# A change to a kernel

A Trainium2 kernel in Tile. Each change is traced through the code before it is run; then its result is given, and at the end why.

## The inputs

The reference program's inputs, by name, type and shape:

~~~text
x: float32 [8, 512, 256]
cond_256: float32 [8, 64]
L0_cond_attn_gamma_w: float32 [256, 64]
L0_cond_attn_beta_w: float32 [256, 64]
L0_cond_W_q: float32 [256, 256]
L0_cond_W_k: float32 [256, 256]
L0_cond_W_v: float32 [256, 256]
L0_cond_W_o: float32 [256, 256]
L0_cond_attn_alpha_w: float32 [256, 64]
L0_cond_ffn_gamma_w: float32 [256, 64]
L0_cond_ffn_beta_w: float32 [256, 64]
L0_cond_gate_w: float32 [1024, 256]
L0_cond_hidden_w: float32 [1024, 256]
L0_cond_out_w: float32 [256, 1024]
L0_cond_out_b: float32 [256]
L0_cond_ffn_alpha_w: float32 [256, 64]
L1_cond_weight: float32 [256]
L1_cond_bias: float32 [256]
L1_cond_lin_w: float32 [256, 64]
L1_cond_lin_b: float32 [256]
~~~

## The kernel

This version passes the check below.

~~~python
from contextlib import ExitStack
import numpy as np
import concourse.bacc as bacc
import concourse.bass as bass
import concourse.tile as tile
from concourse import mybir
from concourse._compat import with_exitstack
from concourse.bass_utils import run_bass_kernel_spmd
from concourse.masks import make_identity
F32 = mybir.dt.float32
F32R = mybir.dt.float32r
I32 = mybir.dt.int32
AF = mybir.ActivationFunctionType
ALU = mybir.AluOpType
AX = mybir.AxisListType
PSUM = bass.MemoryType.PSUM
P = 128
B, L, D = 8, 512, 256
H, DH = 16, 16
DP = 32
VB = 2 * DH + 2
DT = 64
DHID = 4 * D
NC = L // P
NCC = D // P
NF = DHID // P
NCH = 2 * B
L2 = L // 2
HS, KQ = 64, 59
EPS_RMS = 1e-6
EPS_LN = 1e-5
SCALE = 0.25
LEAD = 14
HTB = 4
EB = 5
ORDERED = {mybir.EngineType.PE}
@with_exitstack
def block_kernel(ctx: ExitStack, tc: tile.TileContext, a: dict, out: bass.AP):
    nc = tc.nc
    const = ctx.enter_context(tc.tile_pool(name="const", bufs=1))
    work = ctx.enter_context(tc.tile_pool(name="work", bufs=1))
    small = ctx.enter_context(tc.tile_pool(name="small", bufs=3))
    psum = ctx.enter_context(tc.tile_pool(name="psum", bufs=7, space=PSUM))
    avp = ctx.enter_context(tc.tile_pool(name="avp", bufs=1, space=PSUM))
    def bank(name):
        return psum.tile([P, L], F32, tag="bank", name=name)
    def raw_tile(shape, name):
        return work.tile(shape, F32, tag="hT", name=name, bufs=HTB)
    xn_of, x1_of = {}, {}
    rows_dma = []
    def load(dst, src):
        if rows_dma:
            with tc.issue_after(rows_dma[-1]):
                nc.sync.dma_start(out=dst, in_=src)
        else:
            nc.sync.dma_start(out=dst, in_=src)
    def load_xn(b):
        xn_of[b] = work.tile([P, NC, D], F32, tag="xn", name=f"xn{b}")
        load(xn_of[b], a["x"][b].rearrange("(p c) d -> p c d", c=NC))
    def load_x1(b):
        x1_of[b] = work.tile([P, NC, D], F32, tag="x1", name=f"x1_{b}", bufs=2)
        load(x1_of[b], a["x"][b].rearrange("(p c) d -> p c d", c=NC))
    load_xn(0)
    tT = const.tile([DT + 1, B], F32, name="tT")
    load(tT, a["tT"])
    conda = work.tile([DT + 1, 4 * D], F32, tag="e", name="conda", bufs=EB)
    load(conda, a["condw"][:, : 4 * D])
    condw = const.tile([DT + 1, 3 * D], F32, name="condw")
    wraw = {}
    def load_weight(n):
        wraw[n] = raw_tile([P, NCC, D], f"raw_{n}")
        load(wraw[n], a[n].rearrange("(c p) e -> p c e", p=P))
    for n in ("wq", "wk", "wv"):
        load_weight(n)
    gbT = const.tile([P, 4 * NCC, B], F32, name="gbT")
    NB = 4
    qk2 = [const.tile([P, 2, 2, L], F32R, name=f"qk2_{i}") for i in range(NB)]
    ident = const.tile([P, P], F32, name="ident")
    make_identity(nc, ident)
    for i, t in enumerate(qk2):
        engine = nc.vector if i < 2 else nc.gpsimd
        engine.memset(t[:, 0].bitcast(F32), 0.0)
        engine.memset(t[:, 1].bitcast(F32), 1.0)
    identr = const.tile([P, P], F32R, name="identr")
    nc.vector.tensor_copy(identr, ident)
    vaug = [const.tile([P, NC * H // 2 * VB + 1], F32, name=f"vaug{i}") for i in range(2)]
    for t in vaug:
        nc.gpsimd.memset(t, 1.0)
    def split(hi, lo, src, hi_engine, lo_engine):
        if hi_engine is nc.scalar:
            nc.scalar.copy(hi, src)
        else:
            hi_engine.tensor_copy(hi, src)
        lo_engine.tensor_tensor(lo, src, hi.bitcast(F32), ALU.subtract)
    def products(out, pairs):
        n = len(pairs)
        for i, (lh, ll, rh, rl) in enumerate(pairs):
            nc.tensor.matmul(out, lhsT=lh, rhs=rh, start=(i == 0), stop=False)
            nc.tensor.matmul(out, lhsT=lh, rhs=rl, start=False, stop=False)
            nc.tensor.matmul(out, lhsT=ll, rhs=rh, start=False, stop=(i == n - 1))
    def rsqrt(v, n, tag, engine):
        y = small.tile([P, n], I32, tag=f"y{tag}", name=f"y{tag}")
        t = small.tile([P, n], F32, tag=f"t{tag}", name=f"t{tag}")
        yf = y.bitcast(F32)
        nc.vector.tensor_scalar(y, v.bitcast(I32), -0.5, float(0x5F3759DF), ALU.mult, ALU.add)
        for _ in range(3):
            if engine is nc.vector:
                nc.vector.scalar_tensor_tensor(t, v, -0.5, yf, ALU.mult, ALU.mult)
                nc.vector.tensor_tensor(t, t, yf, ALU.mult)
                nc.vector.scalar_tensor_tensor(yf, t, 1.5, yf, ALU.add, ALU.mult)
            else:
                engine.tensor_tensor(t, v, yf, ALU.mult)
                engine.tensor_tensor(t, t, yf, ALU.mult)
                engine.tensor_scalar(t, t, -0.5, 1.5, ALU.mult, ALU.add)
                engine.tensor_tensor(yf, yf, t, ALU.mult)
        return yf
    def normed(dst, src, n, tag, engine):
        ss = small.tile([P, n], F32, tag=f"ss{tag}", name="ss")
        for c in range(n):
            sq = work.tile([P, D], F32, tag="sq", name="sq", bufs=1)
            nc.scalar.activation(sq, src[:, c, :], AF.Square, accum_out=ss[:, c : c + 1])
        v = small.tile([P, n], F32, tag=f"ms{tag}", name="ms")
        nc.vector.tensor_scalar(v, ss, 1.0 / D, EPS_RMS, ALU.mult, ALU.add)
        r = rsqrt(v, n, tag, engine)
        for c in range(n):
            nc.vector.tensor_scalar(dst[:, c, :], src[:, c, :], r[:, c : c + 1], None, ALU.mult)
    def transposed(xs, hi, lo, b, gb0, name, lo_engine):
        ps = bank(f"ps_t{name}").rearrange("p (k l) -> p k l", k=NCC)
        for cc in range(NCC):
            for c in range(2):
                nc.tensor.transpose(
                    ps[:, cc, c * P : (c + 1) * P], xs[:, c, cc * P : (cc + 1) * P], ident
                )
        for cc in range(NCC):
            gamma = gbT[:, gb0 + cc, b : b + 1]
            beta = gbT[:, gb0 + NCC + cc, b : b + 1]
            xf = work.tile([P, L2], F32, tag="xf", name="xf", bufs=2)
            nc.scalar.activation(xf, ps[:, cc], AF.Identity, bias=beta, scale=gamma)
            split(hi[:, cc], lo[:, cc], xf, nc.vector, lo_engine)
    def condition_rows(ps, b, blocks):
        t = work.tile([DT + 1, P], F32, tag="trep", name=f"trep{b}", bufs=2)
        nc.gpsimd.tensor_copy(t, tT[:, b : b + 1].broadcast_to([DT + 1, P]))
        for k, i in enumerate(blocks):
            nc.tensor.matmul(
                ps[:, k * D : (k + 1) * D],
                lhsT=t,
                rhs=condw[:, i * D : (i + 1) * D],
                start=True,
                stop=True,
            )
    w2p = {}
    def weight_parts(n, hi_engine, lo_engine):
        w2p[n] = tuple(const.tile([P, NCC, D], F32R, name=f"{n}_{i}") for i in "hl")
        split(*w2p[n], wraw.pop(n), hi_engine, lo_engine)
    def conditions():
        ps = bank("ps_gb")
        for i in range(4 * NCC):
            nc.tensor.matmul(
                ps[:, i * B : (i + 1) * B],
                lhsT=conda[:, i * P : (i + 1) * P],
                rhs=tT,
                start=True,
                stop=True,
            )
        nc.scalar.copy(gbT.rearrange("p i b -> p (i b)"), ps[:, : 4 * NCC * B])
    xT_of, stage, al_of = {}, {}, {}
    def parts_tile(name):
        return work.tile([P, 2, NCC, L], F32R, tag="T", name=name)
    def prep_norm(b):
        normed(xn_of[b], xn_of[b], NC, "a", nc.vector if b == 0 else nc.gpsimd)
    def prep_transpose(b, half):
        if half == 0:
            xT_of[b] = parts_tile(f"xT{b}")
        t = xT_of[b][:, :, :, half * L2 : (half + 1) * L2]
        xs = xn_of[b][:, 2 * half : 2 * half + 2]
        engine = nc.vector if b == 0 else nc.gpsimd
        transposed(xs, t[:, 0], t[:, 1], b, 0, f"a{b}_{half}", engine)
    qk_ps = {}
    def prep_qk(n, i, l0=0, l1=L):
        b, c = divmod(n, 2)
        x = xT_of[b]
        wh, wl = w2p[("wq", "wk")[i]]
        if l0 == 0:
            qk_ps[n, i] = bank(f"ps_qk{n}_{i}")
        ps = qk_ps[n, i][:, l0:l1]
        products(
            ps,
            [
                (
                    wh[:, cc, c * P : (c + 1) * P],
                    wl[:, cc, c * P : (c + 1) * P],
                    x[:, 0, cc, l0:l1],
                    x[:, 1, cc, l0:l1],
                )
                for cc in range(NCC)
            ],
        )
        if i == 0 and l0 == 0:
            stage[n] = work.tile([P, 4, L], F32R, tag="qks", name=f"qks{n}")
        t = stage[n][:, :, l0:l1]
        split(t[:, 1 + i], t[:, 3 * i], ps, nc.scalar, nc.vector)
    def qk_rows(g, us=(0, 1)):
        n, gp = divmod(g, 2)
        t = stage[n]
        dst = qk2[g % NB].rearrange("(r f) i u l -> r f i u l", f=4)
        for u in us:
            rows = slice((2 * gp + u) * 2 * DH, (2 * gp + u + 1) * 2 * DH)
            for f, parts in enumerate((t[:, 1:3], t[:, 1::2], t[:, 0::2])):
                d = nc.sync.dma_start(
                    out=dst[:, f, :, u, :].bitcast(F32), in_=parts[rows].bitcast(F32)
                )
        rows_dma.append(d.ins)
    def prep_v(b, half):
        x = xT_of[b]
        wh, wl = w2p["wv"]
        ps = bank(f"ps_v{b}_{half}").rearrange("p (c d) -> p c d", d=D)
        for i in range(2):
            c = slice((2 * half + i) * P, (2 * half + i + 1) * P)
            products(
                ps[:, i, :],
                [
                    (x[:, 0, cc, c], x[:, 1, cc, c], wh[:, cc, :], wl[:, cc, :])
                    for cc in range(NCC)
                ],
            )
        n = NC * H // 2
        dst = vaug[b % 2][:, : n * VB].rearrange("p (g e) -> p g e", e=VB)
        dst = dst[:, half * n // 2 : (half + 1) * n // 2]
        src = ps.rearrange("p c (h j d) -> p (c h) j d", j=2, d=DH)
        for j in range(2):
            nc.scalar.copy(dst[:, :, 3 * j : 3 * j + 2 * DH - 1 : 2], src[:, :, j])
    def prep_alpha(b):
        ps = bank(f"ps_al{b}")
        condition_rows(ps, b, (0,))
        al_of[b] = work.tile([P, D], F32, tag="ala", name=f"ala{b}")
        nc.vector.tensor_copy(al_of[b], ps[:, :D])
    def unit(i):
        g, r = divmod(i, 8)
        return (g, r // 2, r % 2) if g else (g, r % 4, r // 4)
    nmax, nparts = {}, {}
    def max_unit(i):
        g, qc, u = unit(i)
        if i % 8 == 0:
            nmax[g] = small.tile([P, NC, 2, 2], F32, tag="nm", name=f"nm{i}", bufs=2)
        t = qk2[g % NB]
        for j in range(2):
            ps = bank(f"ps_m{i}_{j}")
            rows = slice(j * HS, j * HS + KQ)
            nc.tensor.matmul(
                ps,
                lhsT=t[rows, 0, u, qc * P : (qc + 1) * P],
                rhs=t[rows, 1, u, :],
                start=True,
                stop=True,
            )
            nc.vector.tensor_reduce(
                nmax[g][:, qc, u, j : j + 1], ps, AX.X, ALU.max, negate=True
            )
        if i % 8 == 7 and g > 0:
            max_split(g)
    def max_split(g, us=slice(2)):
        if g not in nparts:
            nparts[g] = small.tile([P, NC, 2, 2, 2], F32R, tag="nhl", name=f"nhl{g}", bufs=2)
        t = nparts[g][:, :, us]
        split(t[..., 0], t[..., 1], nmax[g][:, :, us], nc.vector, nc.vector)
    def max_rows(g, us=(0, 1)):
        t = nparts[g][:, :, us[0] : us[-1] + 1]
        n = 4 * len(us)
        ps = bank(f"ps_mt{g}_{us[0]}").bitcast(F32R)[:n]
        for qc in range(NC):
            nc.tensor.transpose(
                ps[:, qc * P : (qc + 1) * P], t[:, qc].rearrange("p u j t -> p (u j t)"), identr
            )
        m = work.tile([n, L], F32R, tag="mrow", name=f"mrow{g}_{us[0]}")
        nc.scalar.copy(m, ps.bitcast(F32))
        for i in range(2 * len(us)):
            u, j = us[i // 2], i % 2
            r = j * HS + KQ
            d = nc.sync.dma_start(
                out=qk2[g % NB][r : r + 5 : 4, 0, u, :].bitcast(F32),
                in_=m[2 * i : 2 * i + 2].bitcast(F32),
            )
        rows_dma.append(d.ins)
    es = {}
    def score_unit(i):
        g, kc, u = unit(i)
        t = qk2[g % NB]
        e = work.tile([P, 2, L], F32, tag="e", name=f"e{i}", bufs=EB)
        for j in range(2):
            ps = bank(f"ps_s{i}_{j}")
            rows = slice(j * HS, (j + 1) * HS)
            nc.tensor.matmul(
                ps,
                lhsT=t[rows, 1, u, kc * P : (kc + 1) * P],
                rhs=t[rows, 0, u, :],
                start=True,
                stop=True,
            )
            nc.scalar.activation(e[:, j, :], ps, AF.Exp, scale=SCALE)
        es[g, kc, u] = e
    avs, ovs, ods = {}, {}, {}
    def values(g, kc, us=(1, 0)):
        b, i = divmod(g, 4)
        if g not in avs:
            avs[g] = avp.tile([P, L], F32, tag="av", name=f"av{g}")
        for u in us:
            e = es.pop((g, kc, u))
            for j in (1, 0):
                h = 2 * u + j
                v = (kc * H // 2 + 2 * i + u) * VB + 3 * j
                nc.tensor.matmul(
                    avs[g][h * DP : (h + 1) * DP, :],
                    lhsT=vaug[b % 2][:, v : v + DP],
                    rhs=e[:, j, :],
                    start=(kc == 0),
                    stop=(kc == NC - 1),
                )
        if kc < NC - 1 or 1 not in us:
            return
        sb = work.tile([P, L], F32, tag="avsb", name=f"avsb{g}")
        nc.scalar.copy(sb, avs.pop(g))
        c, gp = divmod(i, 2)
        if gp == 0:
            ovs[b, c] = work.tile([P, L], F32, tag="ov", name=f"ov{b}_{c}", bufs=2)
        if i == 0:
            ods[b] = work.tile([H, L], F32, tag="od", name=f"od{b}")
        nc.sync.dma_start(out=ovs[b, c][gp * HS : (gp + 1) * HS, :], in_=sb[0::2, :])
        for j in range(2):
            r = 4 * i + j
            first = (1, DP + 29)[j]
            nc.sync.dma_start(out=ods[b][r : r + 3 : 2, :], in_=sb[first :: 2 * DP, :])
    rhl, rrow, o_of = {}, {}, {}
    def denominators(b):
        od = ods.pop(b)
        ps = bank(f"ps_d{b}")[:, : NC * H]
        for c in range(NC):
            nc.tensor.transpose(
                ps[:, c * H : (c + 1) * H], od[:, c * P : (c + 1) * P], ident[:H, :H]
            )
        r = small.tile([P, NC, H], F32, tag="rec", name="rec", bufs=1)
        nc.vector.reciprocal(r, ps.rearrange("p (c h) -> p c h", h=H))
        t = small.tile([P, NC, 2, H], F32R, tag="rhl", name="rhl", bufs=1)
        split(t[:, :, 0], t[:, :, 1], r, nc.vector, nc.vector)
        rhl[b] = t
    def denominator_rows(b):
        t = rhl.pop(b)
        ps = bank(f"ps_dr{b}").bitcast(F32R)[: 2 * H]
        for c in range(NC):
            nc.tensor.transpose(
                ps[:, c * P : (c + 1) * P], t[:, c].rearrange("p t h -> p (t h)"), identr
            )
        rrow[b] = work.tile([2 * H, L], F32R, tag="rrow", name=f"rrow{b}")
        nc.scalar.copy(rrow[b], ps.bitcast(F32))
    def normalized(b, c):
        if c == 0:
            o_of[b] = parts_tile(f"o{b}")
        ov = ovs.pop((b, c))
        ps = bank(f"ps_n{b}_{c}")
        nc.tensor.matmul(ps, lhsT=selr[:, c, :], rhs=rrow[b], start=True, stop=True)
        nc.vector.tensor_tensor(ov, ov, ps, ALU.mult)
        split(o_of[b][:, 0, c], o_of[b][:, 1, c], ov, nc.scalar, nc.gpsimd)
    def attention_out(b, half):
        o = o_of[b]
        wh, wl = w2p["wo"]
        ps = bank(f"ps_ao{b}_{half}").rearrange("p (c d) -> p c d", d=D)
        for i in range(2):
            c = slice((2 * half + i) * P, (2 * half + i + 1) * P)
            products(
                ps[:, i, :],
                [(o[:, 0, k, c], o[:, 1, k, c], wh[:, k, :], wl[:, k, :]) for k in range(NCC)],
            )
        t = work.tile([P, 2, D], F32, tag="t", name=f"ao{b}_{half}", bufs=2)
        nc.vector.tensor_tensor(
            t, ps, al_of[b].unsqueeze(1).broadcast_to([P, 2, D]), ALU.mult
        )
        two = x1_of[b][:, 2 * half : 2 * half + 2, :]
        nc.gpsimd.tensor_tensor(two, t, two, ALU.add)
    rows = const.tile([P, 2, D], F32, name="rows")
    w2 = const.tile([P, D], F32, name="w2")
    wgh = [const.tile([P, NF, 2, NCC, P], F32R, name=f"wgh_{i}") for i in "hl"]
    wout = [const.tile([P, NF, D], F32R, name=f"wout_{i}") for i in "hl"]
    ob = const.tile([2 * DP, D], F32R, name="ob")
    one2 = const.tile([2 * DP, P], F32R, name="one2")
    selr = const.tile([2 * H, 2, P], F32R, name="selr")
    def load_rows():
        for i, n in enumerate(("weight", "bias")):
            load(rows[:, i, :], a[n].partition_broadcast(P))
        nc.gpsimd.tensor_tensor(w2, rows[:, 0, :], rows[:, 0, :], ALU.mult)
        raw = raw_tile([2 * DP, D], "raw_ob")
        load(raw, a["out_b"].partition_broadcast(2 * DP))
        nc.vector.tensor_copy(ob, raw)
        nc.vector.tensor_tensor(ob[DP:], raw[DP:], ob[DP:].bitcast(F32), ALU.subtract)
        nc.gpsimd.memset(one2.bitcast(F32), 0.0)
        for r in (0, DP):
            nc.gpsimd.memset(one2[r : r + 1].bitcast(F32), 1.0)
        sel = raw_tile([2 * H, 2, P], "sel")
        load(sel, a["sel"])
        nc.gpsimd.tensor_copy(selr, sel)
    def load_wo():
        load_weight("wo")
        weight_parts("wo", nc.scalar, nc.gpsimd)
    def load_wgh(f):
        raw = raw_tile([P, 2, NCC, P], f"rawg{f}")
        load(raw, a["wgh"][f])
        split(wgh[0][:, f], wgh[1][:, f], raw, nc.scalar, nc.gpsimd)
    def load_wout(f):
        raw = raw_tile([P, 2, D], f"rawo{f}")
        load(raw, a["wout"][f : f + 2].rearrange("f p d -> p f d"))
        split(wout[0][:, f : f + 2], wout[1][:, f : f + 2], raw, nc.scalar, nc.gpsimd)
    alf, shf, xs_of, fT, hTs, accs = {}, {}, {}, {}, {}, {}
    def ffn_rows(b):
        ps = bank(f"ps_fa{b}")
        condition_rows(ps, b, (1, 2))
        al = work.tile([P, D], F32, tag="alf", name=f"alf{b}")
        sh = work.tile([P, D], F32, tag="shf", name=f"shf{b}")
        nc.vector.tensor_copy(al, ps[:, :D])
        nc.scalar.activation(sh, ps[:, D:], AF.Tanh)
        nc.gpsimd.tensor_tensor(sh, sh, rows[:, 1, :], ALU.add)
        nc.gpsimd.tensor_tensor(sh, sh, rows[:, 0, :], ALU.mult)
        nc.gpsimd.tensor_tensor(sh, sh, rows[:, 1, :], ALU.add)
        alf[b], shf[b] = al, sh
    def ffn_norm(b, half):
        xs = work.tile([P, 2, D], F32, tag="xs", name=f"xs{b}_{half}")
        normed(xs, x1_of[b][:, 2 * half : 2 * half + 2], 2, "f", nc.gpsimd)
        xs_of[b, half] = xs
    def ffn_transpose(b, half):
        t = work.tile([P, 2, NCC, L2], F32R, tag="fT", name=f"fT{b}_{half}", bufs=2)
        transposed(xs_of.pop((b, half)), t[:, 0], t[:, 1], b, 2 * NCC, f"f{b}_{half}", nc.gpsimd)
        fT[b, half] = t
    def hidden(b, half, f):
        x = fT[b, half]
        ps = bank(f"ps_h{b}_{half}_{f}").rearrange("p (i l) -> p i l", i=2)
        for i in range(2):
            products(
                ps[:, i],
                [
                    (wgh[0][:, f, i, cc], wgh[1][:, f, i, cc], x[:, 0, cc], x[:, 1, cc])
                    for cc in range(NCC)
                ],
            )
        h = work.tile([P, L2], F32, tag="h", name=f"h{b}_{half}_{f}", bufs=2)
        nc.scalar.activation(h, ps[:, 0], AF.Tanh, scale=0.5)
        nc.vector.scalar_tensor_tensor(h, h, 1.0, ps[:, 0], ALU.add, ALU.mult)
        nc.vector.scalar_tensor_tensor(h, h, 0.5, ps[:, 1], ALU.mult, ALU.mult)
        t = work.tile([P, 2, L2], F32R, tag="hT", name=f"hT{b}_{half}_{f}", bufs=HTB)
        split(t[:, 0], t[:, 1], h, nc.scalar, nc.gpsimd)
        hTs[b, half, f] = t
    def ffn_out(b, half, f):
        if f == 0:
            accs[b, half] = bank(f"ps_y{b}_{half}").rearrange("p (c d) -> p c d", d=D)
            nc.tensor.matmul(
                accs[b, half],
                lhsT=one2,
                rhs=ob.unsqueeze(1).broadcast_to([2 * DP, 2, D]),
                start=True,
                stop=False,
            )
        ps, t = accs[b, half], hTs.pop((b, half, f))
        for c in range(2):
            for i, j in ((0, 0), (0, 1), (1, 0)):
                nc.tensor.matmul(
                    ps[:, c, :],
                    lhsT=t[:, i, c * P : (c + 1) * P],
                    rhs=wout[j][:, f, :],
                    start=False,
                    stop=(f == NF - 1 and c == 1 and i == 1),
                )
    def finish(b, half):
        n = 2
        x2 = x1_of[b][:, 2 * half : 2 * half + 2, :]
        t = work.tile([P, 2, D], F32, tag="t", name=f"t{b}_{half}", bufs=2)
        nc.vector.tensor_tensor(
            t, accs.pop((b, half)), alf[b].unsqueeze(1).broadcast_to([P, n, D]), ALU.mult
        )
        nc.vector.tensor_tensor(x2, t, x2, ALU.add)
        st = small.tile([P, n, 6], F32, tag="st", name="st")
        mv = small.tile([P, n, 2], F32, tag="mv", name="mv")
        for i in range(n):
            nc.vector.bn_stats(st[:, i, :], x2[:, i, :])
            nc.vector.bn_aggr(mv[:, i, :], st[:, i, :])
        v = small.tile([P, n], F32, tag="v", name="v")
        nc.vector.tensor_scalar(v, mv[:, :, 1], EPS_LN, None, ALU.add)
        r = rsqrt(v, n, "l", nc.vector)
        for i in range(n):
            nc.vector.tensor_scalar(
                x2[:, i, :], x2[:, i, :], mv[:, i, 0:1], r[:, i : i + 1], ALU.subtract, ALU.mult
            )
        engine = nc.vector if b == B - 1 else nc.gpsimd
        nc.vector.tensor_tensor(x2, x2, w2.unsqueeze(1).broadcast_to([P, n, D]), ALU.mult)
        engine.tensor_tensor(x2, x2, shf[b].unsqueeze(1).broadcast_to([P, n, D]), ALU.add)
        nc.sync.dma_start(
            out=out[b].rearrange("(p c) d -> p c d", c=NC)[:, 2 * half : 2 * half + 2, :], in_=x2
        )
    plan = {}
    def at(t, f, *args):
        plan.setdefault(t, []).append((f, args))
    UB = 32
    for b in range(B):
        t = UB * (b - 1)
        if b > 0:
            if b > 1:
                at(t - 12, load_xn, b)
            at(max(t, 4), prep_norm, b)
            for half in range(2):
                at(t + 11 + half, prep_transpose, b, half)
                at(t + 13 + half, prep_qk, 2 * b, half)
                at(t + 16 + half, prep_v, b, half)
                at(t + 26 + half, prep_qk, 2 * b + 1, half)
            at(t + 14, qk_rows, 4 * b)
            at(t + 17, qk_rows, 4 * b + 1)
            at(t + 27, qk_rows, 4 * b + 2)
            at(t + 33, qk_rows, 4 * b + 3)
        at(t + UB + 18, load_x1, b)
        at(t + UB + 20, prep_alpha, b)
        t = UB * (b + 1)
        at(t + 3, denominators, b)
        at(t + 4, denominator_rows, b)
        for half in range(2):
            at(t + 5 + half, normalized, b, half)
            at(t + 8 + half, attention_out, b, half)
        at(t + 10, ffn_rows, b)
        for half in range(2):
            t0 = t + 14 + 16 * half
            at(t0 - 4, ffn_norm, b, half)
            at(t0 - 1, ffn_transpose, b, half)
            for f in range(NF):
                at(t0 + 2 * f, hidden, b, half, f)
                at(t0 + 2 * f + 3, ffn_out, b, half, f)
            at(t0 + 2 * NF + 2, finish, b, half)
    at(6, load_rows)
    at(7, load_wo)
    for f in range(NF):
        at(8 + 2 * f, load_wgh, f)
        if f % 2 == 0:
            at(9 + 4 * f, load_wout, f)
    nu = UB * B
    weight_parts("wq", nc.vector, nc.vector)
    prep_norm(0)
    conditions()
    weight_parts("wk", nc.scalar, nc.gpsimd)
    weight_parts("wv", nc.scalar, nc.gpsimd)
    for half in range(2):
        prep_transpose(0, half)
    for half in range(2):
        for i in range(2):
            prep_qk(0, i, half * L2, (half + 1) * L2)
    qk_rows(0, (0,))
    qk_rows(0, (1,))
    qk_rows(1)
    m = 0
    for u in range(2):
        for _ in range(4):
            max_unit(m)
            m += 1
        max_split(0, slice(u, u + 1))
        if u == 0:
            max_rows(0, (0,))
            prep_v(0, 0)
            prep_v(0, 1)
    at(3, max_rows, 0, (1,))
    at(0, prep_qk, 1, 0)
    at(1, prep_qk, 1, 1)
    at(3, qk_rows, 2)
    at(3, load_xn, 1)
    at(3, load, condw, a["condw"][:, 4 * D :])
    at(5, qk_rows, 3)
    with tc.manual_schedule(engines=ORDERED):
        for i in range(max(plan) + 1):
            if i < nu:
                score_unit(i)
                for _ in range(2):
                    if m < min(nu, i + min(LEAD, 11 + i // 2) + 1):
                        max_unit(m)
                        m += 1
                if i % 8 == 4 and i + 4 < nu:
                    max_rows((i + 4) // 8)
            if 1 <= i <= 8:
                g, kc, u = unit(i - 1)
                values(g, kc, (u,))
            if i % 2 == 1 and 11 <= i <= nu + 1:
                values(*unit(i - 3)[:2])
            for f, args in plan.get(i, ()):
                f(*args)
def kernel(**inputs):
    g = {k: np.asarray(v) for k, v in inputs.items()}
    l0 = {k[len("L0_cond_") :]: v for k, v in g.items() if k.startswith("L0_cond_")}
    l1 = {k[len("L1_cond_") :]: v for k, v in g.items() if k.startswith("L1_cond_")}
    tT = np.ones((DT + 1, B), np.float32)
    tT[:DT] = g["cond_256"].T
    condw = np.zeros((DT + 1, 7 * D), np.float32)
    names = ("attn_gamma_w", "attn_beta_w", "ffn_gamma_w", "ffn_beta_w", "attn_alpha_w", "ffn_alpha_w")
    for i, w in enumerate([l0[n] for n in names] + [l1["lin_w"]]):
        condw[:DT, i * D : (i + 1) * D] = w.T
    condw[DT, 6 * D :] = l1["lin_b"]
    def hidden_blocks(w):
        return w.reshape(NF, P, NCC, P).transpose(0, 3, 2, 1)
    sel = np.zeros((2, H, 2, 8, DH), np.float32)
    for h in range(H):
        sel[:, h, h // 8, h % 8] = 1.0
    sel = sel.reshape(2 * H, 2, P)
    arrays = {
        "x": g["x"],
        "tT": tT,
        "condw": condw,
        "wq": l0["W_q"].T,
        "wk": l0["W_k"].T,
        "wv": l0["W_v"].T,
        "wo": l0["W_o"].T,
        "sel": sel,
        "wgh": np.stack([hidden_blocks(l0["gate_w"]), hidden_blocks(l0["hidden_w"])], axis=2),
        "wout": l0["out_w"].T.reshape(NF, P, D),
        "out_b": l0["out_b"],
        "weight": l1["weight"],
        "bias": l1["bias"],
    }
    arrays = {k: np.ascontiguousarray(v) for k, v in arrays.items()}
    nc = bacc.Bacc("TRN2", target_bir_lowering=False, num_devices=1)
    aps = {
        k: nc.dram_tensor(k, v.shape, mybir.dt.from_np(v.dtype), kind="ExternalInput").ap()
        for k, v in arrays.items()
    }
    out = nc.dram_tensor("out", (B, L, D), F32, kind="ExternalOutput").ap()
    with tile.TileContext(nc, schedule_with_timeline_sim=True) as tc:
        block_kernel(tc, aps, out)
    r = run_bass_kernel_spmd(nc, [arrays], core_ids=[0])
    return r.results[0]["out"]
~~~

## The check

Each version is built for the chip and then run in the instruction-level simulator with its race detector on. The run must end, and the outputs must be finite and agree with the reference within bounds. A version can fail by a data race, a semaphore race, a deadlock, NaN or inf, wrong values, a read of memory that it has not written, or a refusal by the build. The simulator fills memory that was never written with NaN and refuses most reads of bytes that still belong to an earlier tile. Tile gives a tile its slot at its first write; tiles of one tag take their slots in the order in which the code first writes them, while other ready work may be reordered; a deadlock over slots is found when the kernel is built.

## Change 1, to the kernel above

~~~diff
--- before.py
+++ after.py
@@ -33,6 +33,19 @@
 LEAD = 14
 HTB = 4
 EB = 5
+T_NORM = 0
+T_T = 11, 12
+T_QK = 13, 14, 26, 27
+T_V = 16, 17
+T_ROWS = 14, 17, 27, 33
+T_D, T_DR = 3, 5
+T_N = 6, 7
+T_O = 8, 9
+T_F = 14
+T_FN = 5, 5
+T_FT = 2, 2
+T_Y = 3
+T_MR = 5
 ORDERED = {mybir.EngineType.PE}
 @with_exitstack
 def block_kernel(ctx: ExitStack, tc: tile.TileContext, a: dict, out: bass.AP):
@@ -42,6 +55,7 @@
     small = ctx.enter_context(tc.tile_pool(name="small", bufs=3))
     psum = ctx.enter_context(tc.tile_pool(name="psum", bufs=7, space=PSUM))
     avp = ctx.enter_context(tc.tile_pool(name="avp", bufs=1, space=PSUM))
+    dram = ctx.enter_context(tc.tile_pool(name="dram", bufs=1, space=bass.MemoryType.DRAM))
     def bank(name):
         return psum.tile([P, L], F32, tag="bank", name=name)
     def raw_tile(shape, name):
@@ -65,7 +79,6 @@
     load(tT, a["tT"])
     conda = work.tile([DT + 1, 4 * D], F32, tag="e", name="conda", bufs=EB)
     load(conda, a["condw"][:, : 4 * D])
-    condw = const.tile([DT + 1, 3 * D], F32, name="condw")
     wraw = {}
     def load_weight(n):
         wraw[n] = raw_tile([P, NCC, D], f"raw_{n}")
@@ -137,17 +150,6 @@
             xf = work.tile([P, L2], F32, tag="xf", name="xf", bufs=2)
             nc.scalar.activation(xf, ps[:, cc], AF.Identity, bias=beta, scale=gamma)
             split(hi[:, cc], lo[:, cc], xf, nc.vector, lo_engine)
-    def condition_rows(ps, b, blocks):
-        t = work.tile([DT + 1, P], F32, tag="trep", name=f"trep{b}", bufs=2)
-        nc.gpsimd.tensor_copy(t, tT[:, b : b + 1].broadcast_to([DT + 1, P]))
-        for k, i in enumerate(blocks):
-            nc.tensor.matmul(
-                ps[:, k * D : (k + 1) * D],
-                lhsT=t,
-                rhs=condw[:, i * D : (i + 1) * D],
-                start=True,
-                stop=True,
-            )
     w2p = {}
     def weight_parts(n, hi_engine, lo_engine):
         w2p[n] = tuple(const.tile([P, NCC, D], F32R, name=f"{n}_{i}") for i in "hl")
@@ -229,11 +231,9 @@
         src = ps.rearrange("p c (h j d) -> p (c h) j d", j=2, d=DH)
         for j in range(2):
             nc.scalar.copy(dst[:, :, 3 * j : 3 * j + 2 * DH - 1 : 2], src[:, :, j])
-    def prep_alpha(b):
-        ps = bank(f"ps_al{b}")
-        condition_rows(ps, b, (0,))
+    def load_alpha(b):
         al_of[b] = work.tile([P, D], F32, tag="ala", name=f"ala{b}")
-        nc.vector.tensor_copy(al_of[b], ps[:, :D])
+        load(al_of[b], cond_rows[b, :D].partition_broadcast(P))
     def unit(i):
         g, r = divmod(i, 8)
         return (g, r // 2, r % 2) if g else (g, r % 4, r // 4)
@@ -408,17 +408,28 @@
         load(raw, a["wout"][f : f + 2].rearrange("f p d -> p f d"))
         split(wout[0][:, f : f + 2], wout[1][:, f : f + 2], raw, nc.scalar, nc.gpsimd)
     alf, shf, xs_of, fT, hTs, accs = {}, {}, {}, {}, {}, {}
+    cond_rows = dram.tile([B, 3 * D], F32, name="cond_rows")
+    def condition_rows():
+        w = work.tile([DT + 1, 3 * D], F32, tag="e", name="condw", bufs=EB)
+        load(w, a["condw"][:, 4 * D :])
+        r = work.tile([B, 3 * D], F32, tag="e", name="rows8", bufs=EB)
+        for i in range(3):
+            ps = bank(f"ps_c{i}")[:B, :D]
+            nc.tensor.matmul(
+                ps, lhsT=tT, rhs=w[:, i * D : (i + 1) * D], start=True, stop=True
+            )
+            nc.scalar.activation(
+                r[:, i * D : (i + 1) * D], ps, AF.Tanh if i == 2 else AF.Copy
+            )
+        sh = r[:, 2 * D :]
+        nc.gpsimd.tensor_tensor(sh, sh, rows[:B, 1, :], ALU.add)
+        nc.gpsimd.tensor_tensor(sh, sh, rows[:B, 0, :], ALU.mult)
+        nc.gpsimd.tensor_tensor(sh, sh, rows[:B, 1, :], ALU.add)
+        load(cond_rows, r)
     def ffn_rows(b):
-        ps = bank(f"ps_fa{b}")
-        condition_rows(ps, b, (1, 2))
-        al = work.tile([P, D], F32, tag="alf", name=f"alf{b}")
-        sh = work.tile([P, D], F32, tag="shf", name=f"shf{b}")
-        nc.vector.tensor_copy(al, ps[:, :D])
-        nc.scalar.activation(sh, ps[:, D:], AF.Tanh)
-        nc.gpsimd.tensor_tensor(sh, sh, rows[:, 1, :], ALU.add)
-        nc.gpsimd.tensor_tensor(sh, sh, rows[:, 0, :], ALU.mult)
-        nc.gpsimd.tensor_tensor(sh, sh, rows[:, 1, :], ALU.add)
-        alf[b], shf[b] = al, sh
+        t = work.tile([P, 2, D], F32, tag="fr", name=f"fr{b}")
+        load(t.rearrange("p i d -> p (i d)"), cond_rows[b, D:].partition_broadcast(P))
+        alf[b], shf[b] = t[:, 0], t[:, 1]
     def ffn_norm(b, half):
         xs = work.tile([P, 2, D], F32, tag="xs", name=f"xs{b}_{half}")
         normed(xs, x1_of[b][:, 2 * half : 2 * half + 2], 2, "f", nc.gpsimd)
@@ -500,39 +511,38 @@
         if b > 0:
             if b > 1:
                 at(t - 12, load_xn, b)
-            at(max(t, 4), prep_norm, b)
+            at(max(t, 4) + T_NORM, prep_norm, b)
             for half in range(2):
-                at(t + 11 + half, prep_transpose, b, half)
-                at(t + 13 + half, prep_qk, 2 * b, half)
-                at(t + 16 + half, prep_v, b, half)
-                at(t + 26 + half, prep_qk, 2 * b + 1, half)
-            at(t + 14, qk_rows, 4 * b)
-            at(t + 17, qk_rows, 4 * b + 1)
-            at(t + 27, qk_rows, 4 * b + 2)
-            at(t + 33, qk_rows, 4 * b + 3)
+                at(t + T_T[half], prep_transpose, b, half)
+                at(t + T_QK[half], prep_qk, 2 * b, half)
+                at(t + T_V[half], prep_v, b, half)
+                at(t + T_QK[2 + half], prep_qk, 2 * b + 1, half)
+            for i in range(4):
+                at(t + T_ROWS[i], qk_rows, 4 * b + i)
         at(t + UB + 18, load_x1, b)
-        at(t + UB + 20, prep_alpha, b)
+        at(t + UB + 22, load_alpha, b)
         t = UB * (b + 1)
-        at(t + 3, denominators, b)
-        at(t + 4, denominator_rows, b)
+        at(t + T_D, denominators, b)
+        at(t + T_DR, denominator_rows, b)
         for half in range(2):
-            at(t + 5 + half, normalized, b, half)
-            at(t + 8 + half, attention_out, b, half)
-        at(t + 10, ffn_rows, b)
+            at(t + T_N[half], normalized, b, half)
+            at(t + T_O[half], attention_out, b, half)
+        at(t + 18, ffn_rows, b)
         for half in range(2):
-            t0 = t + 14 + 16 * half
-            at(t0 - 4, ffn_norm, b, half)
-            at(t0 - 1, ffn_transpose, b, half)
+            t0 = t + T_F + 16 * half
+            at(t0 - T_FN[half], ffn_norm, b, half)
+            at(t0 - T_FT[half], ffn_transpose, b, half)
             for f in range(NF):
                 at(t0 + 2 * f, hidden, b, half, f)
-                at(t0 + 2 * f + 3, ffn_out, b, half, f)
-            at(t0 + 2 * NF + 2, finish, b, half)
+                at(t0 + 2 * f + T_Y, ffn_out, b, half, f)
+            at(t0 + 2 * NF - 2 + T_Y, finish, b, half)
     at(6, load_rows)
     at(7, load_wo)
     for f in range(NF):
         at(8 + 2 * f, load_wgh, f)
         if f % 2 == 0:
             at(9 + 4 * f, load_wout, f)
+    at(20, condition_rows)
     nu = UB * B
     weight_parts("wq", nc.vector, nc.vector)
     prep_norm(0)
@@ -562,7 +572,6 @@
     at(1, prep_qk, 1, 1)
     at(3, qk_rows, 2)
     at(3, load_xn, 1)
-    at(3, load, condw, a["condw"][:, 4 * D :])
     at(5, qk_rows, 3)
     with tc.manual_schedule(engines=ORDERED):
         for i in range(max(plan) + 1):
@@ -572,8 +581,8 @@
                     if m < min(nu, i + min(LEAD, 11 + i // 2) + 1):
                         max_unit(m)
                         m += 1
-                if i % 8 == 4 and i + 4 < nu:
-                    max_rows((i + 4) // 8)
+                if i % 8 == T_MR and i + 8 - T_MR < nu:
+                    max_rows(i // 8 + 1)
             if 1 <= i <= 8:
                 g, kc, u = unit(i - 1)
                 values(g, kc, (u,))
~~~

### Trace

**Step 1. The diff by hunk.**
- Constants: T_NORM, T_T, T_QK, T_V, T_ROWS, T_D, T_DR, T_N, T_O, T_F, T_FN, T_FT, T_Y and T_MR are added.
- Pools: a DRAM pool `dram`, bufs=1.
- The const tile `condw` [65, 768] goes.
- The old `condition_rows(ps, b, blocks)` and tag `trep` go.
- `prep_alpha` becomes `load_alpha`, a broadcast DMA into tag `ala`.
- New `condition_rows()`: two tiles of tag `e`, three banks, and DRAM tile `cond_rows` [8, 768].
- `ffn_rows`: one tile, tag `fr` [128, 2, 256], replaces `alf` and `shf`.
- Plan: `load_alpha` +22, `denominator_rows` +5, `normalized` +6/+7, `ffn_rows` +18, `ffn_norm` t0-5, `ffn_transpose` t0-2, `finish` t0+17, and `condition_rows` at 20.
- The old load of `condw` at step 3 goes; `max_rows` moves to i % 8 == 5.

**Step 2. Operands of the new matmuls.** `lhsT=tT` is [65, 8] and `rhs=w[:, i*D:(i+1)*D]` is [65, 256]. The output `bank(...)[:B, :D]` is [8, 256] fp32, 1024 bytes in one 2 KiB bank. K agrees at 65 and M is 8. Each group has start=True and its own bank tile, so no group clears another's bits. The activations read PSUM and write fp32 SBUF. The GpSimd operations touch only `r[:, 2*D:]` and `rows[:B]`, both in SBUF and starting at partition 0, so the no-PSUM rule for GpSimd holds.

**Step 3. Are the values the same?** `w` loads columns 4D to 7D: attention alpha, ffn alpha, `lin_w`. Row 64 of `tT` is one and supplies `lin_b`. Chunk 2 gets Tanh; chunks 0 and 1 get Copy. Row b of the product is what the old replicated `lhsT` put in every partition. The three GpSimd operations keep the sequence +bias, *weight, +bias. `cond_rows[b, :D]` is attention alpha. `cond_rows[b, D:]` has 512 elements, so `t[:, 0]` is ffn alpha and `t[:, 1]` is the shift. The consumers in `finish` match these.

**Step 4. Who writes before the first read?** `rows` is written by `load_rows` at 6, before step 20. `r` is filled in all three chunks before `load(cond_rows, r)`. The first `load_alpha(0)` is at -32+32+22 = 22; the first `ffn_rows(0)` is at 32+18 = 50. `cond_rows` is defined before any step runs, so the closure in `load_alpha` resolves. Could the DRAM read overtake the DRAM write? The Trainium skill (DMA: Bandwidth & Descriptors) says two DMAs on one queue are not ordered and a completion wait is needed. `cond_rows` comes from `dram.tile`, so its accesses are tracked as those of a tile and a semaphore wait is emitted.

**Step 5. Can tag `e` with five slots deadlock at step 20?** At i=19, score_unit(19) runs and then `values(*unit(16)[:2])` pops e16 and e17. At i=20, e20 is written, leaving e18, e19 and e20 live. Then w and r come: five in all. The slots for w and r are freed by the values of step 19, which precede the new matmuls in PE order.

At i=21, e21 comes before the values that free e18 and e19; even if it has to take the slot of w or r, w is freed by the three `ps_c` matmuls, already earlier on PE. Those need the load of w and three banks. The banks are drained by activations into r, whose slot does not depend on e21. At i=21 values then frees e18 and e19 for e22. r is freed by its own DMA, which needs the activations, `rows` and GpSimd. No cycle. Sizes are 3072 bytes against the 4096-byte slot.

**Step 6. Does `issue_after` close a loop?** At step 20 the last entry of `rows_dma` is from `qk_rows(5)` at 17. At 22 it is `max_rows(3)` of step 21, which depends on max units already traced and on `mrow`. Neither needs `cond_rows` or w, so the added edges point backwards only.

**Step 7. `max_rows` one step later.** Does nparts[1] exist at i=5? m starts at 8; limits 12, 13, 15, 16 give m = 10, 12, 14, 16 after i=0..3. Unit 15 has run at i=3 and `max_split(1)` with it. In the middle, at i=8k+5, m is 8k+20, beyond 8k+16. score_unit(8g) is at 8g, while the rows are written at 8g-3, so trace order is right. Last: i=253 gives 256 < 256, false, so group 32 is never asked for; i=245 serves group 31. `max_rows(0, (1,))` stays at 3, before u=1 begins at i=4.

**Step 8. Attention tail, t = 32(b+1).** The last values of batch b fall at 32b+33 = t+1. Denominators are at t+3, rows at t+5, normalized at t+6 and t+7, output at t+8 and t+9. Tag `T` has one slot: o lives from t+6 to t+9, and the next xT starts at t+11 and ends at t+27. For b=0: o0 from 38 to 41, xT2 at 43. `ov` of the next batch first appears at t+9, after both pops. `od` likewise.

**Step 9. FFN positions.** `ffn_norm(b,0)` at t+9 reads chunks 0 and 1, written by attention_out at t+8. Half 1 is at t+25. `xs` has one slot: popped at t+12, rewritten at t+25, popped at t+28. `fT` has two slots: at t+28 (b,1) takes the slot of (b-1,1), last read by hidden at t+12. `finish` is at t0+17, the same step as ffn_out f=7 (t0+14+3). The code registers ffn_out first, so the list runs it first; `stop` falls on c=1, i=1, and finish follows. For the last batch t=256, finish lands at 303, inside `range(max(plan)+1)`.

**Step 10. One-slot tags.** `fr`: loaded at t+18, last read at t+47, next load at t+50. `ala`: last read at t+9, next load at t+22. x1(b+2) loads at 32b+82, after finish(b,1) at 32b+79. No load waits on something later than itself.

**Step 11. Space and leftovers.** `condw` (3072 bytes), `trep`, `alf` and `shf` are gone; only `fr` (2048 bytes) comes, so SBUF use falls. Banks stay at 7+1. No call of `prep_alpha` or of the old `condition_rows` signature is left. T_T, T_QK, T_V and T_ROWS equal the old offsets.

**Step 12. Weighing.** No fault was found. The riskiest new access is the broadcast read of `cond_rows` by `load_alpha` at 22, closed by `cond_rows = dram.tile(...)`, which puts write and read under tile tracking. Next is the five-slot squeeze at step 20, closed by the early release of w. What remains is the builder's acceptance of the DRAM tile forms. The forecast is a pass.

Verdict before the run: it passes the check (chance of passing: 87 in 100).

### Result

The version passed the check.

## Why change 1 passed

A near version deadlocked:

~~~text
DeadlockException: Deadlock detected!
Tile trep3_4606 (needed by I-4607, InstTensorCopy from kernel.py::142) is waiting for a slot of tag 'trep' of pool 'work' (bufs=2); all of that tag's slots are held by trep2_3254, trep2_4122.
Tile alf1_2774 (needed by I-2776, InstTensorCopy from kernel.py::416) is waiting for a slot of tag 'alf' of pool 'work' (bufs=1); all of that tag's slots are held by alf0_1488.
Tile ps_s76_0_2845 (needed by I-2846, InstMatmult from kernel.py::292) is waiting for a slot of tag 'bank' of pool 'psum' (bufs=7); all of that tag's slots are held by ps_fa1_2769, ps_m89_0_2813, ps_m89_1_2816, ps_s75_0_2807, ps_s75_1_2810, ps_ta3_0_2831, ps_y0_1_2414.
[cut]
~~~

From that version to this one (the hunks that bear on the fault; 6 others are left out):

~~~diff
--- before.py
+++ after.py
@@ -34,5 +34,18 @@
 HTB = 4
 EB = 5
-ORDERED = {mybir.EngineType.PE, mybir.EngineType.Activation, mybir.EngineType.DVE}
+T_NORM = 0
+T_T = 11, 12
+T_QK = 13, 14, 26, 27
+T_V = 16, 17
+T_ROWS = 14, 17, 27, 33
+T_D, T_DR = 3, 5
+T_N = 6, 7
+T_O = 8, 9
+T_F = 14
+T_FN = 5, 5
+T_FT = 2, 2
+T_Y = 3
+T_MR = 5
+ORDERED = {mybir.EngineType.PE}
 @with_exitstack
 def block_kernel(ctx: ExitStack, tc: tile.TileContext, a: dict, out: bass.AP):
@@ -138,15 +151,4 @@
             nc.scalar.activation(xf, ps[:, cc], AF.Identity, bias=beta, scale=gamma)
             split(hi[:, cc], lo[:, cc], xf, nc.vector, lo_engine)
-    def condition_rows(ps, b, blocks):
-        t = work.tile([DT + 1, P], F32, tag="trep", name=f"trep{b}", bufs=2)
-        nc.gpsimd.tensor_copy(t, tT[:, b : b + 1].broadcast_to([DT + 1, P]))
-        for k, i in enumerate(blocks):
-            nc.tensor.matmul(
-                ps[:, k * D : (k + 1) * D],
-                lhsT=t,
-                rhs=condw[:, i * D : (i + 1) * D],
-                start=True,
-                stop=True,
-            )
     w2p = {}
     def weight_parts(n, hi_engine, lo_engine):
@@ -409,15 +409,26 @@
         split(wout[0][:, f : f + 2], wout[1][:, f : f + 2], raw, nc.scalar, nc.gpsimd)
     alf, shf, xs_of, fT, hTs, accs = {}, {}, {}, {}, {}, {}
+    cond_rows = dram.tile([B, 3 * D], F32, name="cond_rows")
+    def condition_rows():
+        w = work.tile([DT + 1, 3 * D], F32, tag="e", name="condw", bufs=EB)
+        load(w, a["condw"][:, 4 * D :])
+        r = work.tile([B, 3 * D], F32, tag="e", name="rows8", bufs=EB)
+        for i in range(3):
+            ps = bank(f"ps_c{i}")[:B, :D]
+            nc.tensor.matmul(
+                ps, lhsT=tT, rhs=w[:, i * D : (i + 1) * D], start=True, stop=True
+            )
+            nc.scalar.activation(
+                r[:, i * D : (i + 1) * D], ps, AF.Tanh if i == 2 else AF.Copy
+            )
+        sh = r[:, 2 * D :]
+        nc.gpsimd.tensor_tensor(sh, sh, rows[:B, 1, :], ALU.add)
+        nc.gpsimd.tensor_tensor(sh, sh, rows[:B, 0, :], ALU.mult)
+        nc.gpsimd.tensor_tensor(sh, sh, rows[:B, 1, :], ALU.add)
+        load(cond_rows, r)
     def ffn_rows(b):
-        ps = bank(f"ps_fa{b}")
-        condition_rows(ps, b, (1, 2))
-        al = work.tile([P, D], F32, tag="alf", name=f"alf{b}")
-        sh = work.tile([P, D], F32, tag="shf", name=f"shf{b}")
-        nc.vector.tensor_copy(al, ps[:, :D])
-        nc.scalar.activation(sh, ps[:, D:], AF.Tanh)
-        nc.gpsimd.tensor_tensor(sh, sh, rows[:, 1, :], ALU.add)
-        nc.gpsimd.tensor_tensor(sh, sh, rows[:, 0, :], ALU.mult)
-        nc.gpsimd.tensor_tensor(sh, sh, rows[:, 1, :], ALU.add)
-        alf[b], shf[b] = al, sh
+        t = work.tile([P, 2, D], F32, tag="fr", name=f"fr{b}")
+        load(t.rearrange("p i d -> p (i d)"), cond_rows[b, D:].partition_broadcast(P))
+        alf[b], shf[b] = t[:, 0], t[:, 1]
     def ffn_norm(b, half):
         xs = work.tile([P, 2, D], F32, tag="xs", name=f"xs{b}_{half}")
@@ -501,31 +512,29 @@
             if b > 1:
                 at(t - 12, load_xn, b)
-            at(max(t, 4), prep_norm, b)
+            at(max(t, 4) + T_NORM, prep_norm, b)
             for half in range(2):
-                at(t + 11 + half, prep_transpose, b, half)
-                at(t + 13 + half, prep_qk, 2 * b, half)
-                at(t + 16 + half, prep_v, b, half)
-                at(t + 26 + half, prep_qk, 2 * b + 1, half)
-            at(t + 14, qk_rows, 4 * b)
-            at(t + 17, qk_rows, 4 * b + 1)
-            at(t + 27, qk_rows, 4 * b + 2)
-            at(t + 33, qk_rows, 4 * b + 3)
+                at(t + T_T[half], prep_transpose, b, half)
+                at(t + T_QK[half], prep_qk, 2 * b, half)
+                at(t + T_V[half], prep_v, b, half)
+                at(t + T_QK[2 + half], prep_qk, 2 * b + 1, half)
+            for i in range(4):
+                at(t + T_ROWS[i], qk_rows, 4 * b + i)
         at(t + UB + 18, load_x1, b)
-        at(t + UB + 20, prep_alpha, b)
+        at(t + UB + 22, load_alpha, b)
         t = UB * (b + 1)
-        at(t + 3, denominators, b)
-        at(t + 4, denominator_rows, b)
+        at(t + T_D, denominators, b)
+        at(t + T_DR, denominator_rows, b)
         for half in range(2):
-            at(t + 5 + half, normalized, b, half)
-            at(t + 8 + half, attention_out, b, half)
-        at(t + 10, ffn_rows, b)
+            at(t + T_N[half], normalized, b, half)
+            at(t + T_O[half], attention_out, b, half)
+        at(t + 18, ffn_rows, b)
         for half in range(2):
-            t0 = t + 14 + 16 * half
-            at(t0 - 4, ffn_norm, b, half)
-            at(t0 - 1, ffn_transpose, b, half)
+            t0 = t + T_F + 16 * half
+            at(t0 - T_FN[half], ffn_norm, b, half)
+            at(t0 - T_FT[half], ffn_transpose, b, half)
             for f in range(NF):
                 at(t0 + 2 * f, hidden, b, half, f)
-                at(t0 + 2 * f + 3, ffn_out, b, half, f)
-            at(t0 + 2 * NF + 2, finish, b, half)
+                at(t0 + 2 * f + T_Y, ffn_out, b, half, f)
+            at(t0 + 2 * NF - 2 + T_Y, finish, b, half)
     at(6, load_rows)
     at(7, load_wo)
~~~

The place most easily broken is the one-slot tile of ffn alpha and shift, read until `finish(b,1)`. The near version shows the fault. It called `ffn_rows(1)` at 64+10=74, but `finish(0,1)`, the last reader of `alf0`, stood at 62+18=80.

Its `ORDERED` also held `Activation` and `DVE`. The copy into `alf1`, on DVE, therefore had to issue before that finish, yet it needed the slot that the finish frees: "Tile alf1_2774 ... held by alf0_1488". Later DVE and ScalarE work stood behind it (for ScalarE likely through `shf1`), so `ps_m89`, `ps_s75` and `ps_ta3` likely stayed undrained. `ps_fa1` and the open accumulator `ps_y0_1` filled the seven banks, and PE stopped at `ps_s76_0`. The `trep3` wait is likely downstream.

Three things hold the new version clear. `ORDERED` is `{mybir.EngineType.PE}`. `ffn_rows` takes no bank and no DVE or ScalarE instruction, only a load. `at(t + 18, ffn_rows, b)` gives 82 for batch 1, after `finish(0,1)` at 62+17=79.

The kernel before change 1 still had `ffn_rows` at +10; there `ORDERED` with PE alone let the copy into `alf1` issue after the finish.

The deciding rule, that an ordered engine cannot pass an instruction waiting for a slot, comes from the code and the message.

The trace in hindsight. Step 10 holds: `fr` is loaded at t+18, last read at t+47 and loaded again at t+50, which recounts correctly and is the order that the near version, with DVE in `ORDERED`, did not keep. Step 5 also holds: e18, e19, e20, w and r make five, and w is released by matmuls that precede the values of step 21. The trace did not name `ORDERED = {mybir.EngineType.PE}`, which stood in both versions it compared. Step 4 rested on the builder tracking a `dram.tile`; the pass settles that doubt for the checker, as it does the acceptance of the DRAM forms left open in step 12. Chip behaviour is not run.

To carry over. When a one-slot tile is written by work placed in a manual schedule, compare the step of its next write with the step of the last reader of the old tile, and check whether the writer's engine is in the ordered set and whether a PSUM bank is held meanwhile.
